# A change to a kernel

A Trainium2 kernel in raw Bass. Each change is traced through the code before it is run; then its result is given, and at the end why.

## The inputs

From the reference program:

~~~python
kernel_name = 'mk_decoder_postln_d2_seqx_r8_f0a696'
~~~

The reference program's inputs, by name, type and shape:

~~~text
x: float32 [2, 256, 256]
ctx_2048: float32 [2, 512, 256]
mask_BxS2_bk0: bool [2, 512]
L0_attn_W_qkv: float32 [768, 256]
L0_attn_W_out: float32 [256, 256]
L0_ffn_gate_w: float32 [8, 256]
L0_ffn_W: float32 [256, 256]
L0_ffn_atoms: float32 [64, 2048]
L0_ffn_expert_atom_weights: float32 [8, 64]
L0_ffn_importance: float32 [8, 2048]
L0_ffn_mask_idx: int32 [2048]
L1_attn_Wq: float32 [256, 256]
L1_attn_Wk: float32 [256, 256]
L1_attn_Wv: float32 [256, 256]
L1_attn_Wo: float32 [256, 256]
L1_xattn_Wq: float32 [256, 256]
L1_xattn_bq: float32 [256]
L1_xattn_Wkv: float32 [256, 512]
L1_xattn_bkv: float32 [512]
L1_xattn_Wp: float32 [256, 256]
L1_xattn_bp: float32 [256]
L1_ffn_w_gate: float32 [256, 64]
L1_ffn_w_shared_up: float32 [256, 128]
L1_ffn_w_shared_down: float32 [64, 256]
L1_ffn_w_up: float32 [64, 256, 64]
L1_ffn_w_down: float32 [64, 32, 256]
~~~

## The kernel

This version passes the check below. Parts that the changes do not touch are left out, as marked.

~~~python
import math
from contextlib import ExitStack
import numpy as np
import concourse.bass as bass
from concourse import mybir
from concourse.alu_op_type import AluOpType as ALU
ACT = mybir.ActivationFunctionType
AX = mybir.AxisListType
F32 = mybir.dt.float32
BF16 = mybir.dt.bfloat16
F16 = mybir.dt.float16
I32 = mybir.dt.int32
# ... lines 13 to 16 left out
P = 128
B, S, D = 2, 256, 256
N = B * S
TT = N // P
DC = D // P
# ... lines 22 to 31 left out
HX, DHX = 16, 16
PAIR = 2 * DHX
KW = 64
E1, HE, HS, TOPK, CAP = 64, 32, 64, 6, 128
EG = P // HE
NG = E1 // EG
# ... lines 38 to 43 left out
UP_PARTS = 8
# ... lines 45 to 47 left out
SHARE = ((2, 6), 9)
# ... lines 49 to 52 left out
def build(nc, t, out):
    with ExitStack() as ctx:
# ... lines 55 to 57 left out
        def sem(name):
            if name not in sems:
                sems[name] = ctx.enter_context(nc.semaphore(name))
            return sems[name]
        ps = ctx.enter_context(nc.psum_tensor("ps", [P, 8 * 512], F32))
        def bank(k, n=1):
            return ps[:, 512 * k:512 * (k + n)]
        x_tok = [sb("x_even", [P, TT, D]), sb("x_odd", [P, TT, D])]
        xT = [sb("xT_even", [P, DC, N]), sb("xT_odd", [P, DC, N])]
# ... lines 67 to 92 left out
        w_router1 = sb("w_router1", [P, DC, E1])
        w_su = sb("w_su", [P, DC, 2 * HS])
        w_sd = sb("w_sd", [HS, D])
        ident = sb("ident", [P, P])
# ... lines 97 to 112 left out
        def carve(where, at, shape, dt=F32, rows=P):
            words = math.prod(shape) * mybir.dt.size(dt) // 4
            assert at + words <= area[where].shape[1], (where, at, shape)
            v = area[where][0:rows, at:at + words]
# ... lines 117 to 141 left out
        atoms = carve("b", 0, [NS], rows=NA)
# ... lines 143 to 170 left out
        rzT1 = carve("b", 13 * N, [P], rows=H1)
# ... lines 172 to 185 left out
        pair_rows = sb("pair_rows", [HX, D])
        rzTx = sb("rzTx", [HX, P])
        attTx = sb("attTx", [P, 2, DC, P])
        kam, ksc, krs = tiny([KT, HX]), tiny([KT, HX]), tiny([KT, HX])
        vam, vsc, vrs, vup = tiny([DC]), tiny([DC]), tiny([DC]), tiny([DC])
        qam, qsc, qrs = tiny([TT, HX]), tiny([TT, HX]), tiny([TT, HX])
        mxx, nbx = tiny([TT * HX]), tiny([TT * HX])
        zx, rzx = tiny([TT, HX]), tiny([TT, HX])
        sx = carve("a", DC * E1 * 2 * HE, [3, B * M])
        pTx = [carve(where, at + k * KT * P // 2, [KT * P], I16)
               for where, at in (("a", DC * E1 * 2 * HE + 3 * B * M), ("b", 26 * N), ("b", 12 * N)) for k in range(2)]
        w_up = carve("a", 0, [DC, 2, E1 * HE])
        w_down = carve("a", DC * E1 * 2 * HE, [NG, D])
        gate1T = carve("b", 0, [N], rows=E1)
        silu = carve("b", N, [2, N])
        gated = carve("b", 18 * N, [AHEAD, N])
        gate_rows = carve("b", 24 * N, [4, N])
        gates_out = nc.dram_tensor("gates_out", (E1, N), F32).ap()
        hidden = carve("b", 5 * N, [2, N])
        shared = carve("b", 7 * N, [N], rows=HS)
        score1 = carve("b", 8 * N, [TT, E1])
        hot = carve("b", 8 * N + TT * E1, [TOPK, E1])
        picked = carve("b", 8 * N + TT * E1 + TOPK * E1, [TT, E1])
        picked_b = carve("b", 8 * N + 2 * TT * E1 + TOPK * E1, [TT, E1], BF16)
        gate1 = carve("b", 8 * N + 3 * TT * E1 + TOPK * E1, [TT, E1])
        base = 8 * N + 4 * TT * E1 + TOPK * E1
        silu_shared = carve("b", base + N, [N], rows=HS)
        top1, idx1, idx1f = tiny([TT, 8]), tiny([TT, 8], U32), tiny([TT, 8])
        sum1, rsum1 = tiny([TT]), tiny([TT])
        def proj(i):
            return bank(6 + i // 2)[:, D * (i % 2):D * (i % 2) + D]
# ... lines 217 to 223 stand in the diff
            return sum(by_scalar(k) == by_act for k in range(u))
        def turned_by_dma(eng, u):
            n = before5(u, False)
            eng.wait_ge(sem(f"turned_{n % PX}"), 16 * (n // PX + 1))
        def px_free(eng, u):
            if by_scalar(u):
                eng.wait_ge(sem("pTx_ps"), before5(u + 1, True))
            else:
                turned_by_dma(eng, u)
        def pTx_free(eng, u):
            if u >= PT:
                eng.wait_ge(sem("ox_ps"), (u - PT) // 2 + 1)
        def pTx_ready(eng, u):
            if by_scalar(u):
                eng.wait_ge(sem("pTx_act"), before5(u + 1, True))
            else:
                turned_by_dma(eng, u)
        items1 = [(i, c, hh, gp) for i in range(TT) for c in range(DC) for hh in range(1 + i % 2) for gp in range(2)]
        first1 = [next(n for n, x in enumerate(items1) if x[0] == i) for i in range(TT)] + [len(items1)]
        def blocks1(n):
            i, c, hh, gp = items1[n]
            nk = 1 + i % 2
            return [(j, b) for j in range(hh * HU // nk, (hh + 1) * HU // nk) for b in range(nk)]
        def scores1(n):
            return bank(2 * (n % 2), 2)
        block = ctx.enter_context(nc.Block())
        def linker(eng, name):
            count = [0]
            def link(ins):
                count[0] += 1
# ... lines 254 to 257 left out
        def _(sp):
# ... lines 259 to 261 left out
            load("xT", xT[0][:].rearrange("p c n -> p (c n)"), t["xT"])
# ... lines 263 to 276 left out
            load("x", x_tok[0][:], t["x"].rearrange("(i p) d -> p i d", p=P))
# ... lines 278 to 291 left out
            load("w_router1", w_router1[:], t["w_router1"].rearrange(two, p=P), of="stage6")
# ... lines 293 to 297 left out
            if STAGES >= 6:
                sp.wait_ge(sem("qTx_ps"), HX // 2)
                flat = w_up.rearrange("p c k h -> p (c k h)")
                part = DC * 2 * E1 * HE // UP_PARTS
                loaded = 0
                for u in range(TT * HX):
                    if not by_scalar(u):
# ... lines 305 to 309 left out
                    if u % 6 == 5 and loaded < UP_PARTS:
                        load("w_up", flat[:, loaded * part:(loaded + 1) * part], t["w_up"][:, loaded * part:(loaded + 1) * part])
                        loaded += 1
                sp.wait_ge(sem("px_ready"), TT * HX)
                sp.wait_ge(sem("ox_ps"), TT * HX // 2)
# ... lines 315 to 318 left out
                for g in range(NG):
                    if g >= 4:
                        sp.wait_ge(sem("hidden_ready"), g - 3)
                    rows = gates_out[EG * g:EG * (g + 1), :].unsqueeze(0).broadcast_to([HE, EG, N])
                    sp.dma_start(gate_rows[:, g % 4, :], rows).then_inc(sem(f"gate_rows_{g % 4}"), 16)
            for i in range(TT):
                sp.wait_ge(sem("x_ready"), nth(STAGES, i))
                sp.dma_start(out[i * P:(i + 1) * P, :], x_tok[STAGES % 2][:, i, :]).then_inc(sem("out_done"), 16)
            sp.wait_ge(sem("out_done"), 16 * TT)
        @block.gpsimd
        def _(pool):
# ... lines 330 to 336 left out
            link(pool.memset(ident[:], 0.0))
            pool.memset(keep_state[:, S:S + 1], 0.0)
            link(select(ident[:], [[-1, P]], 0, 1, ALU.not_equal, 1.0))
# ... lines 340 to 350 left out
            link(pool.memset(pair_rows[:], 1.0))
# ... lines 352 to 362 left out
            link(select(pair_rows[:], [[1, D]], 0, -DHX, ALU.is_ge, 0.0))
            link(select(pair_rows[:], [[-1, D]], DHX - 1, DHX, ALU.is_ge, 0.0))
# ... lines 365 to 370 left out
            def inverse_deviation(n, i):
                pool.wait_ge(sem("var_ready"), nth(n, i))
# ... lines 373 to 375 left out
            def earlier_or_self(g):
# ... lines 377 to 380 left out
                own = slice(GROUP * g, GROUP * (g + 1))
# ... lines 382 to 423 left out
            for n in range(1, STAGES + 1):
# ... lines 425 to 429 left out
                if n == 3:
                    pool.wait_ge(sem("x_ready"), nth(2, TT - 1))
# ... lines 432 to 436 left out
                if n == 5:
                    pool.wait_ge(sem("x_ready"), nth(4, TT - 1))
                    pool.memset(qTx, 0.0).then_inc(sem("qTx_cleared"), 1)
                    pool.wait_ge(sem("in_stage5"), 4 * 16)
                    pool.wait_ge(sem("xT_ps"), nth(4, TT - 1))
                    pool.tensor_tensor(out=x_tok[0][:], in0=x_tok[0][:], in1=bpx[:].unsqueeze(1).broadcast_to([P, TT, D]),
                                       op=ALU.add).then_inc(sem("bias_added"), 1)
                    for u in range(TT * HX):
                        pool.wait_ge(sem("maxx_ready"), u + 1)
# ... lines 446 to 456 left out
                if n == 3 and STAGES > 3:
                    pool.wait_ge(sem("x_ready"), nth(3, TT - 1))
# ... lines 459 to 461 left out
        def _(act):
# ... lines 463 to 472 left out
                               accum_out=later[:, j:j + 1]).then_inc(sem("same_act"), 1)
            def take_keys(k):
                act.wait_ge(sem("kx_ps"), k + 1)
                act.activation(kx[:, k, :], bank(k % 2)[:, 0:D], ACT.Copy).then_inc(sem("kx_out"), 1)
            chunk = iter(range(GROUP, SJ))
            for c in range(DC):
                for m, b in ((0, 0), (1, 2)):
                    act.wait_ge(sem("qkv_ps"), 3 * c + b + 1)
                    act.activation(exp_kq[c][:, m, :], bank(3 * c + b), ACT.Exp)
                    act.activation(relu_kq[c][:, m, :], bank(3 * c + b), ACT.Relu).then_inc(sem("exp_ready"), 1)
                    if (c, m) == (0, 0):
                        act.wait_ge(sem("mixT_ps"), 1)
                        act.activation(mixT, bank(7)[0:NA, 0:E0], ACT.Copy).then_inc(sem("mixT_ready"), 1)
                    if (c, m) != (1, 1):
                        same_entries(next(chunk))
                    if (c, m) == (1, 0):
                        act.wait_ge(sem("in_imp"), 16)
                        act.activation(imp, imp, ACT.Exp, scale=-1.0).then_inc(sem("imp_ready"), 1)
            same_entries(next(chunk))
            act.wait_ge(sem("in_keys"), 3 * 16)
            for v in range(DC * B):
                c, half = divmod(v, B)
                act.wait_ge(sem("vTx_ps"), v + 1)
                act.activation(vTx[:, c, half * M:(half + 1) * M], bank(6 + v % 2), ACT.Identity,
                               bias=bvx[:, c:c + 1]).then_inc(sem("vTx_ready"), 1)
                same_entries(next(chunk))
                if v % 2:
                    same_entries(next(chunk))
            for j in chunk:
                same_entries(j)
# ... lines 503 to 509 stand in the diff
            def stage2():
                for i in range(TT):
                    act.wait_ge(sem("nb2_ready"), i + 1)
                    act.activation(p2[:, i, :], s2[:, i, :], ACT.Exp, bias=nb2[:, i:i + 1], scale=1.0 / 16,
                                   accum_out=z2[:, i:i + 1]).then_inc(sem("p2_ready"), 1)
                    if i:
                        evac2(i - 1)
                evac2(TT - 1)
            def evac2(i):
                act.wait_ge(sem("pT2_ps"), i + 1)
                act.activation(pT2[:, i].rearrange("p k q -> p (k q)"), bank(4 + i % 2), ACT.Copy).then_inc(sem("pT2_ready"), 1)
            def take_kTx(k):
                act.wait_ge(sem("kTx_ps"), k + 1)
                act.activation(kTx[:, :, k * P:(k + 1) * P], bank(4 + k % 2).bitcast(BF16).rearrange("p (c t) -> p c t", c=HX // 2),
                               ACT.Copy).then_inc(sem("kTx_ready"), 1)
            def stage3():
                act.wait_ge(sem("gap0_ready"), 1)
                act.activation(exp0, gap0, ACT.Exp).then_inc(sem("exp0_ready"), 1)
                for k in range(EARLY, KT):
                    take_keys(k)
                for pair in range(E0 // 2):
                    for c in range(DC):
                        act.wait_ge(sem(f"deltas_{c}"), 16)
                        act.activation(delta[:, c, 2 * pair:2 * pair + 2, :],
                                       raw[:, c, :].rearrange("p (r e) -> p e r", e=E0)[:, 2 * pair:2 * pair + 2, :],
                                       ACT.Copy).then_inc(sem("delta_ready"), 1)
                for k in range(KT):
                    take_kTx(k)
            def stage4():
                for c in range(DC):
                    act.wait_ge(sem("qk1_ps"), 2 * c + 2)
                    act.wait_ge(sem("head_sel_ready"), 1)
                    for j in range(HU):
                        a = act.activation(kT1[:, c, j, :], bank(2 * c + 1), ACT.Copy, scale=head_sel[:, j:j + 1])
                    a.then_inc(sem("kT1_ready"), 1)
                for n, (i, c, hh, gp) in enumerate(items1):
                    nk = 1 + i % 2
                    act.wait_ge(sem("max1_ready"), n + 1)
                    if n >= 2:
                        act.wait_ge(sem("pT1_ps"), 2 * (n - 1))
                    heads = [(g, j) for g in (2 * gp, 2 * gp + 1) for j in range(hh * HU // nk, (hh + 1) * HU // nk)]
                    for x, (g, j) in enumerate(heads):
                        h = HU * (c * UC + g) + j
                        a = act.activation(p1[:, n % 2, x * nk * P:(x + 1) * nk * P], scores1(n)[:, x * nk * P:(x + 1) * nk * P],
                                           ACT.Exp, bias=nmx1[:, n % 2, x:x + 1], accum_out=z1[:, i, h:h + 1])
                        if x % (len(heads) // 2) == len(heads) // 2 - 1:
                            a.then_inc(sem("p1_ready"), 1)
            def stage5():
                act.wait_ge(sem("q_rounded"), 1)
                act.activation(qstack.rearrange("p i (h w) -> p (i h) w", w=KW)[:, :, 3 * DHX:KW],
                               qx.rearrange("p i (h d) -> p (i h) d", d=DHX), ACT.Copy).then_inc(sem("qstack_filled"), 1)
                act.wait_ge(sem("qTx_cleared"), 1)
                for c in range(HX // 2):
                    act.wait_ge(sem("qTx_ps"), c + 1)
                    act.activation(qTx[0:KW, c, 0, :], bank(6 + c % 2)[0:KW, 0:N // 2].bitcast(BF16), ACT.Copy).then_inc(sem("qTx_even"), 1)
                for u in range(TT * HX):
                    i, h = unit5(u)
                    act.wait_ge(sem("biasx_ready"), u + 1)
                    if u >= PX:
                        px_free(act, u - PX)
                    act.activation(px[:, u % PX, :], sx[:, u % 3, :], ACT.Exp, bias=nbx[:, u:u + 1],
                                   accum_out=zx[:, i, h:h + 1]).then_inc(sem("px_ready"), 1)
                    if u >= 2 and by_scalar(u - 2):
                        evac_px(u - 2)
                    if u % HX == 4 and i:
# ... lines 575 to 585 stand in the diff
                pTx_free(act, u)
                act.activation(pTx[u % PT], bank(4 + n % 2).bitcast(I16), ACT.Copy).then_inc(sem("pTx_act"), 1)
            def evac_sums(i):
                act.wait_ge(sem("ox_ps"), HX // 2 * (i + 1))
                if i >= 2:
                    act.wait_ge(sem("proj5"), i - 1)
                for c in range(DC):
                    a = act.activation(attTx[:, i % 2, c, :], bank(6 + i % 2)[:, c * P:(c + 1) * P], ACT.Copy,
                                       scale=vup[:, c:c + 1])
                a.then_inc(sem("sumsx_out"), 1)
            def evac_z(i):
                act.wait_ge(sem("rzTx_ps"), i + 1)
# ... lines 598 to 604 stand in the diff
                        act.wait_ge(sem("gated_ready"), g - 1)
                    act.activation(silu[:, g % 2, :], bank(g % 2), ACT.Silu).then_inc(sem("silu_ready"), 1)
                for g in range(4):
                    silu_of(g)
                act.wait_ge(sem("gate1T_ps"), 1)
                act.activation(gate1T, bank(5)[0:E1, :], ACT.Copy).then_inc(sem("gate1T_ready"), 1)
                silu_of(4)
                act.wait_ge(sem("shared_ps"), 1)
                act.activation(silu_shared, bank(4)[HS:2 * HS, :], ACT.Silu).then_inc(sem("silu_shared_ready"), 1)
                for g in range(5, NG):
                    silu_of(g)
            unit = [None, None, stage2, stage3, stage4, stage5, stage6]
            for n in range(1, STAGES + 1):
                if n > 1:
                    unit[n]()
                if n < STAGES:
                    to_xT(n)
        @block.tensor
        def _(pe):
            def dense(dst, lhsT, rhs, start=True, stop=True, **kw):
                for c in range(DC):
                    mm = pe.matmul(dst, lhsT(c), rhs(c), start=start and c == 0, stop=stop and c == DC - 1, **kw)
                return mm
            pe.wait_ge(sem("in_xT"), 16)
            for c in range(DC):
                pe.wait_ge(sem(f"in_w_qkv0_{c}"), 16)
                if c:
                    pe.wait_ge(sem("first_const_ready"), 1)
                    pe.wait_ge(sem("mix_ready"), 1)
                    pe.transpose(bank(7)[0:NA, 0:E0], mix, ident[0:E0, 0:E0]).then_inc(sem("mixT_ps"), 1)
                for k, m in enumerate((1, 2, 0)):
                    dense(bank(3 * c + k), lambda d: w_qkv0[c][:, d, m, :], lambda d: xT[0][:, d, :]).then_inc(sem("qkv_ps"), 1)
# ... lines 637 to 650 left out
                        pe.matmul(bank(3)[:, 3 * E0 * j:3 * E0 * (j + 1)], same[:, m, (j - m) * P:(j - m + 1) * P], w_parts[:, m, :],
                                  start=j == 0, stop=m == j, skip_group_check=True)
                pe.wait_ge(sem("tri_ready"), SJ // GROUP // 2 * (half + 1))
                for j in mine:
                    mm = pe.matmul(bank(3)[:, 3 * E0 * SJ + j:3 * E0 * SJ + j + 1], same_tri[:, j, :], ones_b[:, 0:1],
                                   start=False, stop=True, skip_group_check=True)
                mm.then_inc(sem("summed_ps"), 1)
            pe.wait_ge(sem("in_ctxT"), 16)
            pe.wait_ge(sem("in_keys"), 3 * 16)
            for v in range(DC * B):
                c, half = divmod(v, B)
                if v >= 2:
                    pe.wait_ge(sem("vTx_ready"), v - 1)
                dense(bank(6 + v % 2), lambda d: wkvx[:, d, D + c * P:D + (c + 1) * P],
                      lambda d: ctxT[:, d, half * M:(half + 1) * M]).then_inc(sem("vTx_ps"), 1)
                if v == 2:
                    sum_entries(0)
            pe.wait_ge(sem("exp_ready"), 1)
            pe.wait_ge(sem("phi_ready"), 1)
            def keys(k):
                if k >= 2:
                    pe.wait_ge(sem("kx_out"), k - 1)
                dense(bank(k % 2)[:, 0:D], lambda d: ctxT[:, d, k * P:(k + 1) * P], lambda d: wkvx[:, d, 0:D]).then_inc(sem("kx_ps"), 1)
            pe.wait_ge(sem("vTx_ready"), DC * B)
            pe.wait_ge(sem("in_w_out0"), 16)
            for c in range(DC):
                pe.wait_ge(sem("lin_ready"), c + 1)
                for i in range(TT):
                    mm = pe.matmul(proj(i), lin[:, c, i * P:(i + 1) * P], w_out0[:, c, :], start=c == 0 and i % 2 == 0,
                                   stop=c == DC - 1, skip_group_check=True)
                    if c == DC - 1:
# ... lines 682 to 688 stand in the diff
                        pe.wait_ge(sem("kTx_ready"), KT)
                    if i >= 2:
                        pe.wait_ge(sem("xT_ready"), nth(n, i - 2))
                    for c in range(DC):
                        mm = pe.transpose(bank(4 + i % 2)[:, c * P:(c + 1) * P], x_tok[n % 2][:, i, c * P:(c + 1) * P], ident[:])
                    mm.then_inc(sem("xT_ps"), 1)
            def tile_of(n, i):
                return lambda c: xT[n % 2][:, c, i * P:(i + 1) * P]
            def stage2():
                pe.wait_ge(sem("kx_out"), EARLY)
                transpose_x(1, [0, 1])
                sum_entries(1)
                for i in range(TT):
                    b = i // (TT // B)
                    if 1 <= i < TT - 1:
                        transpose_x(1, [i + 1])
                    pe.wait_ge(sem("xT_ready"), nth(1, i))
                    if i == 3:
                        pe.wait_ge(sem("place_ready"), 2)
                    dense(bank(i), tile_of(1, i), lambda c: ctxT[:, c, b * M:(b + 1) * M]).then_inc(sem("s2_ps"), 1)
                pe.wait_ge(sem("in_ctx"), 16)
                pe.wait_ge(sem("xT_ready"), nth(1, TT - 1))
                for i in range(TT + 1):
                    if i < TT:
                        pe.wait_ge(sem("p2_ready"), i + 1)
                        if i >= 2:
                            pe.wait_ge(sem("pT2_ready"), i - 1)
                        for k in range(MT):
                            mm = pe.transpose(bank(4 + i % 2)[:, k * P:(k + 1) * P], p2[:, i, k * P:(k + 1) * P], ident[:])
                        mm.then_inc(sem("pT2_ps"), 1)
# ... lines 719 to 725 left out
            def stage3():
# ... lines 727 to 729 left out
                for i in range(TT):
                    pe.wait_ge(sem("xT_ready"), nth(2, i))
                    mm = dense(bank(0)[:, E0 * i:E0 * (i + 1)], tile_of(2, i), lambda c: w_router0[:, c, :])
                mm.then_inc(sem("logit0_ps"), 1)
                for i in range(TT):
                    dense(proj(i), tile_of(2, i), lambda c: w_ffn0[:, c, :]).then_inc(sem("proj3"), 1)
# ... lines 736 to 746 left out
                for y in range(TT * E0 // 2):
# ... lines 748 to 751 left out
                    dense(bank(y % 4), tile_of(2, i),
# ... lines 753 to 755 left out
            def stage4():
                pe.wait_ge(sem("in_stage4"), 4 * 16)
                pe.wait_ge(sem("xT_ready"), nth(3, TT - 1))
                for c in range(DC):
                    for k, w in ((0, wq1), (1, wk1)):
                        dense(bank(2 * c + k), lambda d: w[:, d, c * P:(c + 1) * P], lambda d: xT[1][:, d, :]).then_inc(sem("qk1_ps"), 1)
                for i in range(TT):
                    dense(bank(4 + i // 2)[:, D * (i % 2):D * (i % 2) + D], tile_of(3, i), lambda d: wv1[:, d, :]).then_inc(sem("v1_ps"), 1)
# ... lines 764 to 767 left out
                def scores(n):
# ... lines 769 to 772 left out
                    heads = slice(hh * HU // nk, (hh + 1) * HU // nk)
                    for x in range(2):
                        pe.matmul(bank(2 * (n % 2) + x), ident_b[:], window[:, nk - 1, :], start=True, stop=False)
                    for b in range(nk):
                        kt = i - nk + 1 + b
                        for x in range(2):
                            rows = slice(32 * (2 * gp + x), 32 * (2 * gp + x + 1))
                            dst = bank(2 * (n % 2) + x).rearrange("p (j b k) -> p j b k", b=nk, k=P)[:, :, b, :]
                            mm = pe.matmul(dst, qT1[rows, c, i * P:(i + 1) * P], kT1[rows, c, heads, kt * P:(kt + 1) * P],
                                           start=False, stop=b == nk - 1)
                    mm.then_inc(sem("s1_ps"), 1)
                def turn(n):
                    for x in range(2):
# ... lines 786 to 788 left out
                        for y in range(4):
                            mm = pe.transpose(bank(4 + x)[:, y * P:(y + 1) * P], p1[:, n % 2, (4 * x + y) * P:(4 * x + y + 1) * P], ident[:])
# ... lines 791 to 808 left out
                def turn_z(i):
                    pe.wait_ge(sem("rz1_ready"), i + 1)
                    if i:
                        pe.wait_ge(sem("res4_ready"), i)
                    pe.transpose(bank(7)[0:H1, 0:P], rz1[:, i, :], ident[:]).then_inc(sem("rzT1_ps"), 1)
                def spread_z(i):
                    pe.wait_ge(sem("rzT1_ready"), i + 1)
                    for c in range(DC):
                        mm = pe.matmul(bank(7)[:, (1 + c) * P:(2 + c) * P], head_rows[:, c * P:(c + 1) * P], rzT1,
                                       start=True, stop=True)
                    mm.then_inc(sem("zf1_ps"), 1)
                def project(i):
                    pe.wait_ge(sem("att1_ready"), i + 1)
                    dense(bank(7)[:, 0:D], lambda c: attT1[:, i % 2, c, :], lambda c: wo1[:, c, :]).then_inc(sem("proj4"), 1)
# ... lines 823 to 827 left out
                for n in range(len(items1) + 1):
# ... lines 829 to 832 left out
                    for i in range(TT - 1):
                        if n == first1[i + 1] + 1:
                            turn_z(i)
                        if n == first1[i + 1] + 2:
                            spread_z(i)
# ... lines 838 to 841 left out
                turn_z(TT - 1)
                spread_z(TT - 1)
                project(TT - 1)
            def stage5():
                pe.wait_ge(sem("in_stage5"), 4 * 16)
                pe.wait_ge(sem("xT_ready"), nth(4, TT - 1))
                for i in range(TT):
                    dense(bank(i // 2)[:, D * (i % 2):D * (i % 2) + D], tile_of(4, i), lambda d: wqx[:, d, :]).then_inc(sem("qx_ps"), 1)
# ... lines 850 to 863 left out
                units = TT * HX
                def scores(u):
                    i, h = unit5(u)
                    if u >= 2:
                        pe.wait_ge(sem("maxx_ready"), u - 1)
# ... lines 869 to 881 left out
                def apply(m):
# ... lines 883 to 889 left out
                    for k in range(KT):
                        for dst, h, p in two:
                            mm = pe.matmul(dst, ivh[:, k * HX + h, :], p[:, k * P:(k + 1) * P],
                                           start=first and k == 0, stop=not first and k == KT - 1)
                    mm.then_inc(sem("ox_ps"), 1)
                def turn_z(i):
                    pe.wait_ge(sem("rzx_ready"), i + 1)
                    pe.wait_ge(sem("sumsx_out"), i + 1)
                    pe.transpose(bank(6 + i % 2)[0:HX, 0:P], rzx[:, i, :], ident[:]).then_inc(sem("rzTx_ps"), 1)
                def spread_z(i):
                    pe.wait_ge(sem("rzTx_ready"), i + 1)
                    for c in range(DC):
                        mm = pe.matmul(bank(6 + i % 2)[:, D + c * P:D + (c + 1) * P], pair_rows[:, c * P:(c + 1) * P], rzTx[:],
                                       start=True, stop=True)
                    mm.then_inc(sem("zfx_ps"), 1)
                def project(i):
                    pe.wait_ge(sem("attx_ready"), i + 1)
                    dense(bank(6 + i % 2)[:, 0:D], lambda c: attTx[:, i % 2, c, :], lambda c: wpx[:, c, :]).then_inc(sem("proj5"), 1)
                pe.wait_ge(sem("in_stage5"), 4 * 16)
                for u in range(3):
                    scores(u)
                for u in range(units + 3):
                    if u + 3 < units:
                        scores(u + 3)
                    if 1 <= u <= units and by_scalar(u - 1):
                        turn(u - 1)
                    if u > HX and u % HX == 5:
                        turn_z(u // HX - 1)
                    if u > HX and u % HX == 7:
                        spread_z(u // HX - 1)
                    if u > HX and u % HX == 10:
# ... lines 921 to 945 stand in the diff
                for i in range(TT):
                    for k in range(i + 1):
                        mm = pe.matmul(bank(6)[:, E1 * i:E1 * (i + 1)], (tri_b if k == i else ones_b)[:], picked_b[:, k, :],
                                       start=k == 0, stop=k == i)
                mm.then_inc(sem("count_ps"), 1)
                up(4)
                pe.wait_ge(sem("gate1_ready"), 1)
                for i in range(TT):
                    mm = pe.transpose(bank(5)[0:E1, i * P:(i + 1) * P], gate1[:, i, :], ident[:])
                mm.then_inc(sem("gate1T_ps"), 1)
                dense(bank(4), lambda c: w_su[:, c, :], lambda c: xT[1][:, c, :]).then_inc(sem("shared_ps"), 1)
                up(5)
                def down(g):
                    pe.wait_ge(sem("hidden_ready"), g + 1)
                    for i in range(TT):
                        mm = pe.matmul(proj(i), hidden[:, g % 2, i * P:(i + 1) * P], w_down[:, g, :],
                                       start=g == 0 and i % 2 == 0, stop=g == NG - 1, skip_group_check=True)
                        if g == NG - 1:
                            mm.then_inc(sem("proj6"), 1)
                    if g < NG - 1:
                        mm.then_inc(sem("hidden_used"), 1)
                pe.wait_ge(sem("score1_ready"), 1)
                pe.wait_ge(sem("in_w_down"), 16)
                for g in range(NG):
                    down(g)
                    if g == 0:
                        pe.wait_ge(sem("shared_ready"), 1)
                        for i in range(TT):
                            pe.matmul(proj(i), shared[:, i * P:(i + 1) * P], w_sd[:], start=False, stop=False, skip_group_check=True)
                    if g + AHEAD < NG:
# ... lines 976 to 983 left out
        def _(dve):
            link = linker(dve, "dve_chain")
            TS, TTN, STT = dve.tensor_scalar, dve.tensor_tensor, dve.scalar_tensor_tensor
# ... lines 987 to 1006 left out
            def places():
# ... lines 1008 to 1010 left out
                link(STT(out=offset, in0=idx_low, scalar=float(D), in1=idx_high, op0=ALU.mult, op1=ALU.add))
                link(TTN(out=offset, in0=offset, in1=at_trash, op=ALU.subtract))
            def place_entries(half):
                mine = slice(SJ // 2 * half, SJ // 2 * (half + 1))
# ... lines 1015 to 1033 left out
            for c in range(DC):
# ... lines 1035 to 1037 left out
                link(STT(out=phi_k, in0=exp_kq[c][:, 0, :], scalar=1.0, in1=relu_kq[c][:, 0, :], op0=ALU.min, op1=ALU.add))
# ... lines 1039 to 1047 left out
                STT(out=phi_q, in0=exp_kq[c][:, 1, :], scalar=1.0, in1=relu_kq[c][:, 1, :], op0=ALU.min,
# ... lines 1049 to 1061 left out
            def norm_scale(n, i):
                dve.wait_ge(sem("rstd_ready"), nth(n, i))
                TS(x_tok[n % 2][:, i, :], res[:, i, :], meanvar[:, i, 0:1], rstd[:, i:i + 1],
                   ALU.subtract, ALU.mult).then_inc(sem("x_ready"), 1)
# ... lines 1066 to 1074 left out
            def residual1(i):
                projected(1, i)
                dve.wait_ge(sem("in_x"), 16)
                link(STT(out=res[:, i, :], in0=proj(i), scalar=16 ** -0.5, in1=x_tok[0][:, i, :], op0=ALU.mult, op1=ALU.add))
# ... lines 1079 to 1103 left out
            def quantise_values(c):
# ... lines 1105 to 1107 left out
                link(TS(vup[:, c:c + 1], vsc[:, c:c + 1], 1.0 / TINY16, None, ALU.mult))
# ... lines 1109 to 1111 left out
            def residual2(i):
# ... lines 1113 to 1115 left out
                link(STT(out=res[:, i, :], in0=proj(i), scalar=rz2[:, i:i + 1], in1=x_tok[1][:, i, :], op0=ALU.mult, op1=ALU.add))
            def residual(n):
                def add(i):
                    projected(n, i)
                    link(TTN(out=res[:, i, :], in0=proj(i), in1=x_tok[(n - 1) % 2][:, i, :], op=ALU.add))
                return add
            def residual3(i):
# ... lines 1123 to 1125 left out
                link(TTN(out=res[:, i, :], in0=proj(i), in1=x_tok[0][:, i, :], op=ALU.add))
                for y in range(E0 // 2 * i, E0 // 2 * (i + 1)):
                    dve.wait_ge(sem("y_ps"), y + 1)
                    e = 2 * (y % (E0 // 2))
                    link(STT(out=res[:, i, :], in0=bank(y % 4)[:, 0:D], scalar=gate0[:, i, e:e + 1], in1=res[:, i, :],
                             op0=ALU.mult, op1=ALU.add))
                    STT(out=res[:, i, :], in0=bank(y % 4)[:, D:2 * D], scalar=gate0[:, i, e + 1:e + 2], in1=res[:, i, :],
# ... lines 1133 to 1160 left out
            def stage4():
# ... lines 1162 to 1198 left out
                def normalise(i):
                    dve.wait_ge(sem("zf1_ps"), i + 1)
                    dve.wait_ge(sem("sums1_out"), i + 1)
                    a = attT1[:, i % 2].rearrange("p c q -> p (c q)")
                    TTN(out=a, in0=bank(7)[:, P:P + D], in1=a, op=ALU.mult).then_inc(sem("att1_ready"), 1)
                def add(i):
                    dve.wait_ge(sem("proj4"), i + 1)
                    TTN(out=res[:, i, :], in0=bank(7)[:, 0:D], in1=x_tok[1][:, i, :], op=ALU.add).then_inc(sem("res4_ready"), 1)
# ... lines 1207 to 1218 left out
                for n in range(len(items1)):
                    for i in range(TT - 1):
# ... lines 1221 to 1224 left out
                        if n == first1[i + 1] + 3:
                            normalise(i)
# ... lines 1227 to 1240 left out
                normalise(TT - 1)
# ... lines 1242 to 1244 left out
            def stage5():
# ... lines 1246 to 1270 left out
                def maximum(u):
                    dve.wait_ge(sem("sx_ps"), u + 1)
                    i, h = unit5(u)
                    if u >= 3:
                        dve.wait_ge(sem("px_ready"), u - 2)
                    dve.tensor_tensor_reduce(sx[:, u % 3, :], bank(2 * (u % 2), 2), zero[:].broadcast_to([P, B * M]),
                                             qsc[:, i, h:h + 1], LOWEST, ALU.add, ALU.max,
                                             mxx[:, u:u + 1]).then_inc(sem("maxx_ready"), 1)
                def invert_z(i):
                    dve.wait_ge(sem("px_ready"), HX * (i + 1))
                    dve.reciprocal(rzx[:, i, :], zx[:, i, :]).then_inc(sem("rzx_ready"), 1)
                def normalise(i):
                    dve.wait_ge(sem("zfx_ps"), i + 1)
                    a = attTx[:, i % 2].rearrange("p c q -> p (c q)")
                    TTN(out=a, in0=bank(6 + i % 2)[:, D:2 * D], in1=a, op=ALU.mult).then_inc(sem("attx_ready"), 1)
                def add(i):
                    dve.wait_ge(sem("proj5"), i + 1)
                    dve.wait_ge(sem("bias_added"), 1)
                    TTN(out=res[:, i, :], in0=bank(6 + i % 2)[:, 0:D], in1=x_tok[0][:, i, :], op=ALU.add).then_inc(sem("res5_ready"), 1)
                    dve.wait_ge(sem("res5_ready"), i + 1)
                units = TT * HX
                maximum(0)
                maximum(1)
                for u in range(units):
                    if u + 2 < units:
                        maximum(u + 2)
                    if u >= HX:
                        i = u // HX - 1
                        if u % HX == 1:
                            invert_z(i)
                        if u % HX == 9:
                            normalise(i)
                        if u % HX == 11:
                            add(i)
# ... lines 1305 to 1312 stand in the diff
            def stage6():
                dve.wait_ge(sem("score1_ready"), 1)
                ids = iota_row[:, 0:E1].unsqueeze(1).broadcast_to([P, TOPK, E1])
                for i in range(TT):
                    last = dve.max(top1[:, i, :], score1[:, i, :])
                link(last)
                for i in range(TT):
                    last = dve.max_index(idx1[:, i, :], top1[:, i, :], score1[:, i, :])
                link(last)
                link(dve.tensor_copy(idx1f, idx1))
                link(dve.tensor_reduce(sum1, top1[:, :, 0:TOPK], AX.X, ALU.add))
                link(dve.reciprocal(rsum1, sum1))
                def gate(g):
                    dve.wait_ge(sem("silu_ready"), g + 1)
                    TTN(out=gated[:, g % AHEAD, :], in0=bank(2 + g % 2), in1=silu[:, g % 2, :], op=ALU.mult).then_inc(sem("gated_ready"), 1)
                for i in range(TT):
                    link(TTN(out=hot, in0=idx1f[:, i, 0:TOPK].unsqueeze(2).broadcast_to([P, TOPK, E1]), in1=ids, op=ALU.is_equal))
                    link(dve.tensor_reduce(picked[:, i, :], hot.rearrange("p k e -> p e k"), AX.X, ALU.add))
                    dve.tensor_copy(picked_b[:, i, :], picked[:, i, :]).then_inc(sem("picked_ready"), 1)
                    if i % 2 == 0:
                        gate(i // 2)
                link(TTN(out=gate1, in0=picked, in1=score1, op=ALU.mult))
                link(TTN(out=gate1, in0=gate1, in1=rsum1.unsqueeze(2).broadcast_to([P, TT, E1]), op=ALU.mult))
                gate(2)
                gate(3)
                dve.wait_ge(sem("count_ps"), 1)
                flat = gate1.rearrange("p i e -> p (i e)")
                STT(out=flat, in0=bank(6)[:, 0:TT * E1], scalar=float(CAP), in1=flat, op0=ALU.is_le, op1=ALU.mult).then_inc(sem("gate1_ready"), 1)
                gate(4)
                dve.wait_ge(sem("silu_shared_ready"), 1)
                TTN(out=shared, in0=bank(4)[0:HS, :], in1=silu_shared, op=ALU.mult).then_inc(sem("shared_ready"), 1)
# ... lines 1344 to 1363 left out
def _layout(a):
    def rows(v, shape):
# ... lines 1366 to 1370 left out
    return {
        "x": x, "xT": x.T.reshape(DC, P, N).transpose(1, 0, 2).reshape(P, -1), "w_qkv0_0": w_qkv0[0], "w_qkv0_1": w_qkv0[1],
        "w_out0": a["L0_attn_W_out"].T,
        "ctx": ctx, "ctxT": ctx.T, "mask": rows(a["mask_BxS2_bk0"], (B, M)),
        "w_router0": a["L0_ffn_gate_w"].T, "w_ffn0": a["L0_ffn_W"].T, "atoms": a["L0_ffn_atoms"],
        "mix": a["L0_ffn_expert_atom_weights"], "imp": a["L0_ffn_importance"].reshape(E0, SJ, P).transpose(2, 1, 0).reshape(P, -1),
        "idx": idx.reshape(SJ, P).T, "idx_row": rows(idx, (NS,)),
        "wq1": a["L1_attn_Wq"].T, "wk1": a["L1_attn_Wk"].T, "wv1": a["L1_attn_Wv"].T, "wo1": a["L1_attn_Wo"].T,
        "wqx": a["L1_xattn_Wq"], "wkvx": a["L1_xattn_Wkv"], "wpx": a["L1_xattn_Wp"],
        "bqx": rows(a["L1_xattn_bq"], (D,)), "bkx": rows(a["L1_xattn_bkv"][0:D], (D,)),
        "bvx": a["L1_xattn_bkv"][D:2 * D].reshape(DC, P).T, "bpx": rows(a["L1_xattn_bp"], (D,)),
        "w_router1": a["L1_ffn_w_gate"], "w_su": a["L1_ffn_w_shared_up"], "w_sd": a["L1_ffn_w_shared_down"],
        "w_up": a["L1_ffn_w_up"].reshape(NG, EG, DC, P, 2, HE).transpose(3, 2, 4, 0, 5, 1).reshape(P, -1),
        "w_down": a["L1_ffn_w_down"].reshape(NG, EG, HE, D).transpose(0, 2, 1, 3).reshape(E1 * HE, D),
# ... lines 1385 to 1400 left out
~~~

## The check

Each version is built for the chip and then run in the instruction-level simulator with its race detector on. The run must end, and the outputs must be finite and agree with the reference within bounds. A version can fail by a data race, a semaphore race, a deadlock, NaN or inf, wrong values, a read of memory that it has not written, or a refusal by the build. The simulator fills memory that was never written with NaN and refuses most reads of bytes that still belong to an earlier tile. The race detector takes semaphore waits and drains, with what follows from them, as order. Queue order serves between TensorE's matmuls and transposes, except in the row-tile case below; on another engine it does not order a compute instruction's write after an earlier compute instruction's read, whatever the distance. It also counts as data races, when nothing orders them, two engines on one PSUM bank and 32-partition quadrant, reads included; two matmuls from different row tiles of one tiling mode into one bank and quadrant; and two Pool instructions in which different Q7 cores both read or both write the same 16 partitions, the cores being counted from each operand's start partition. A wait on an engine's compute instruction covers its earlier compute instructions. Most reads of SBUF or PSUM bytes last written under another tensor's name are refused, padding included.

## Change 1, to the kernel above

~~~diff
--- before.py
+++ after.py
@@ -217,7 +217,7 @@
         def nth(n, i):
             return TT * (n - 1) + i + 1
         def by_scalar(u):
-            return u % SHARE[1] in SHARE[0]
+            return u % SHARE[1] in SHARE[0] or u >= TT * HX - 2
         def unit5(u):
             return u // HX, HEADS[u % HX]
         def before5(u, by_act):
@@ -503,7 +503,7 @@
             for k in range(EARLY):
                 take_keys(k)
             def to_xT(n):
-                for i in range(TT):
+                for i in range(TT - 1 if n == 5 else 0, TT):
                     act.wait_ge(sem("xT_ps"), nth(n, i))
                     slot = bank(4 + i % 2)[:, 0:D].rearrange("p (c t) -> p c t", c=DC)
                     act.activation(xT[n % 2][:, :, i * P:(i + 1) * P], slot, ACT.Copy).then_inc(sem("xT_ready"), 1)
@@ -575,11 +575,13 @@
                         evac_sums(i - 1)
                     if u % HX == 6 and i:
                         evac_z(i - 1)
-                for u in (TT * HX - 2, TT * HX - 1):
-                    if by_scalar(u):
-                        evac_px(u)
-                evac_sums(TT - 1)
-                evac_z(TT - 1)
+                evac_px(TT * HX - 2)
+                act.wait_ge(sem("rzTx_ps"), TT)
+                act.activation(rzTx[:], bank(6)[0:HX, 0:P], ACT.Copy).then_inc(sem("rzTx_ready"), 1)
+                evac_px(TT * HX - 1)
+                act.wait_ge(sem("zfx_ps"), TT)
+                act.wait_ge(sem("proj5"), TT - 1)
+                act.activation(attTx[:, 0].rearrange("p c q -> p (c q)"), bank(6)[:, D:2 * D], ACT.Copy).then_inc(sem("sumsx_out"), 1)
             def evac_px(u):
                 n = before5(u + 1, True)
                 act.wait_ge(sem("pTx_ps"), n)
@@ -598,7 +600,7 @@
                 act.activation(rzTx[:], bank(6 + i % 2)[0:HX, 0:P], ACT.Copy).then_inc(sem("rzTx_ready"), 1)
             def stage6():
                 act.wait_ge(sem("score1_ps"), 1)
-                act.activation(score1.rearrange("p i e -> p (i e)"), bank(7)[:, 0:TT * E1], ACT.Sigmoid).then_inc(sem("score1_ready"), 1)
+                act.activation(score1.rearrange("p i e -> p (i e)"), bank(3)[:, 0:TT * E1], ACT.Sigmoid).then_inc(sem("score1_ready"), 1)
                 def silu_of(g):
                     act.wait_ge(sem("up_ps"), g + 1)
                     if g >= 2:
@@ -682,7 +684,8 @@
                         mm.then_inc(sem("proj1"), 1)
             for k in range(EARLY):
                 keys(k)
-            def transpose_x(n, tiles=range(TT)):
+            def transpose_x(n, tiles=None):
+                tiles = tiles or range(TT - 1 if n == 5 else 0, TT)
                 for i in tiles:
                     pe.wait_ge(sem("x_ready"), nth(n, i))
                     if n == 3 and i == 0:
@@ -921,25 +924,50 @@
                         project(u // HX - 1)
                     if u % HX == 4 and u > 2 * HX and u < units:
                         pe.wait_ge(sem("res5_ready"), u // HX - 1)
+                    if u == units:
+                        pe.wait_ge(sem("res5_ready"), TT - 1)
+                        pe.wait_ge(sem("rzx_ready"), TT)
+                        pe.transpose(bank(6)[0:HX, 0:P], rzx[:, TT - 1, :], ident[:]).then_inc(sem("rzTx_ps"), 1)
+                    if u == units + 2:
+                        pe.wait_ge(sem("rzTx_ready"), TT)
+                        for c in range(DC):
+                            mm = pe.matmul(bank(6)[:, D + c * P:D + (c + 1) * P], pair_rows[:, c * P:(c + 1) * P], rzTx[:],
+                                           start=True, stop=True)
+                        mm.then_inc(sem("zfx_ps"), 1)
+                        pe.wait_ge(sem("maxx_ready"), units)
+                        for i in range(TT - 1):
+                            route(i)
                     if u >= 4 and u % 2 == 0:
                         apply(u // 2 - 2)
-                turn_z(TT - 1)
-                spread_z(TT - 1)
+                    if u == units - 2:
+                        pe.wait_ge(sem("maxx_ready"), units - 1)
+                        for i in range(TT - 1):
+                            pe.wait_ge(sem("x_ready"), nth(5, i))
+                            for c in range(DC):
+                                mm = pe.transpose(bank(i // 2)[:, D * (i % 2) + c * P:D * (i % 2) + (c + 1) * P],
+                                                  x_tok[1][:, i, c * P:(c + 1) * P], ident[:])
+                            mm.then_inc(sem("xT_ps"), 1)
                 project(TT - 1)
+                pe.wait_ge(sem("in_w_up"), 16 * UP_PARTS)
+                up_part(0, slice(0, (TT - 1) * P))
+            def route(i):
+                if i == 0:
+                    pe.wait_ge(sem("in_stage6"), 3 * 16)
+                pe.wait_ge(sem("xT_ready"), nth(5, i))
+                return dense(bank(3)[:, E1 * i:E1 * (i + 1)], tile_of(5, i), lambda c: w_router1[:, c, :])
+            def up_part(g, tokens):
+                xs = lambda c: xT[1][:, c, tokens]
+                rows = slice(P * g, P * (g + 1))
+                dense(bank(g % 2)[:, tokens], lambda c: w_up[:, c, 0, rows], xs)
+                return dense(bank(2 + g % 2)[:, tokens], lambda c: w_up[:, c, 1, rows], xs)
             def stage6():
-                pe.wait_ge(sem("in_stage6"), 3 * 16)
-                for i in range(TT):
-                    pe.wait_ge(sem("xT_ready"), nth(5, i))
-                    mm = dense(bank(7)[:, E1 * i:E1 * (i + 1)], tile_of(5, i), lambda c: w_router1[:, c, :])
-                mm.then_inc(sem("score1_ps"), 1)
+                route(TT - 1).then_inc(sem("score1_ps"), 1)
                 def up(g):
+                    if g == 1:
+                        pe.wait_ge(sem("score1_ready"), 1)
                     if g >= 2:
                         pe.wait_ge(sem("gated_ready"), g - 1)
-                    xs = lambda c: xT[1][:, c, :]
-                    rows = slice(P * g, P * (g + 1))
-                    dense(bank(g % 2), lambda c: w_up[:, c, 0, rows], xs)
-                    dense(bank(2 + g % 2), lambda c: w_up[:, c, 1, rows], xs).then_inc(sem("up_ps"), 1)
-                pe.wait_ge(sem("in_w_up"), 16 * UP_PARTS)
+                    up_part(g, slice((TT - 1) * P if g == 0 else 0, N)).then_inc(sem("up_ps"), 1)
                 for g in range(4):
                     up(g)
                 pe.wait_ge(sem("picked_ready"), TT)
@@ -1305,8 +1333,17 @@
                             norm_stats(5, i)
                         if u % HX == NORM_AT:
                             norm_scale(5, i)
+                for i in range(TT - 1):
+                    dve.wait_ge(sem("xT_ps"), nth(5, max(i, 1)))
+                    slot = bank(i // 2)[:, D * (i % 2):D * (i % 2) + D].rearrange("p (c t) -> p c t", c=DC)
+                    dve.tensor_copy(xT[1][:, :, i * P:(i + 1) * P], slot).then_inc(sem("xT_ready"), 1)
                 invert_z(TT - 1)
-                normalise(TT - 1)
+                dve.wait_ge(sem("sumsx_out"), TT)
+                dve.wait_ge(sem("ox_ps"), TT * HX // 2)
+                for c in range(DC):
+                    a = STT(out=attTx[:, 1, c, :], in0=bank(7)[:, c * P:(c + 1) * P], scalar=vup[:, c:c + 1], in1=attTx[:, 0, c, :],
+                            op0=ALU.mult, op1=ALU.mult)
+                a.then_inc(sem("attx_ready"), 1)
                 add(TT - 1)
                 norm_stats(5, TT - 1)
                 norm_scale(5, TT - 1)
~~~

### Trace

1. The hunks in order.
 - `by_scalar` adds units 62 and 63. This touches `before5`, banks 4 and 5, `pTx`, `pTx_ps`, `pTx_act` and SP's DMA turns.
 - ACT `to_xT(5)` now handles only tile 3.
 - The ACT tail of stage 5: `evac_px(62)`, copy of `rzTx` from bank 6, `evac_px(63)`, copy of bank 6 columns 256:512 into `attTx[:, 0]`.
 - The ACT sigmoid reads bank 3 instead of bank 7.
 - `transpose_x(5)` handles only tile 3.
 - PE stage 5: transposes of tiles 0 to 2 into banks 0 and 1 at u=62, the last `turn_z` in bank 6 at u=64, spread and `route` (bank 3) at u=66, and a partial `up_part(0)`. Stage 6 finishes these pieces.
 - DVE copies `xT[1]` tiles 0 to 2, then forms `attTx[:, 1]` with STT.

2. Units 62 and 63. 62%9=8 and 63%9=0, so both were DMA units. There are 7+7=14 older scalar units, so n is 15 and 16: banks 5 and 4. The loop condition `1 <= u <= units and by_scalar(u - 1)` issues `turn(62)` at u=63 and `turn(63)` at u=64. SP tests `if not by_scalar(u)`, so neither is turned twice. The six entries of `pTx` suggest PT=6; `pTx_free(62)` and `pTx_free(63)` then want `ox_ps` 29, which is `apply(28)` at u=60. The inner lines of `turn` are left out; the preceding scalar units 56 and 60 (n=13, 14) are evacuated in ACT trips 58 and 62, before these. `apply(31)` would await `pTx_act` 15 and 16 through `pTx_ready`, though its wait lines are left out. The numbering closes.

3. Transposes at u=62. Do banks 0 and 1 still hold scores? Scores 62 used banks 0 and 1, and `maxx_ready` 63 is `maximum(62)`. Scores 63 sit in banks 2 and 3 and DVE may still be reading them there, a different bank. The wait is also an order between any row tiles of the scores and the full-height transposes.
 The three `then_inc` give `xT_ps` 17, 18, 19, one per tile. DVE awaits 18, 18, 19 through `nth(5, max(i, 1))`, so it never reads bank 0 while PE still writes tile 1 there. Reading bank 0 during the write of bank 1 is legal.

4. Can the wait on `x_ready` 19 at u=62 deadlock? It needs `norm_scale(5,2)` in DVE trip 48+NORM_AT, at most 63. `add(2)` needs `proj5` 3, issued at PE u=58. `maximum(63)` needs `scores(63)`, issued at PE u=60, and `px_ready` 61. ACT trips up to 63 need older turns, and `evac_px(60)` needs `turn(60)` at u=61 and `ox_ps` 28 from u=58. Nothing visible needs PE beyond u=62. Some Pool lines are left out, but its loop advances on `maxx_ready`, which reaches 64. No cycle.

5. `xT_ready` now has two incrementing engines. ACT made 1 to 16; PE waited for `nth(4,3)`=16 before stage 5, and DVE's 17 follows a PE increment made after that. ACT's 20 follows `xT_ps` 20, which follows `x_ready` 20, a DVE instruction issued after 19; the PE wait for 19 in `route(2)` also precedes that transpose. The increments are totally ordered, so no wait can be met by the wrong one.
 The writes to `xT[1]` follow its stage 4 PE readers, which the wait on `xT_ps` covers. No later printed reader appears in stage 5.

6. The last normalisation, PE u=64. Is bank 6 free? `res5_ready` 3 says `add(2)` has read it; `rzx_ready` 4 says `invert_z(3)` wrote `rzx`. DVE gets there after its copies, whose `xT_ps` 19 came at u=62, and after `px_ready` 64. ACT's px work does not wait for u=64. The transpose writes bank 6 rows 0:16, and increments `rzTx_ps` to 4 (three from u=21, 37, 53).
 ACT first does `evac_px(62)`, satisfied by u=63, then copies `rzTx`. The earlier `rzTx` readers were the PE spread at u=55, covered by the wait on 4. Then `evac_px(63)` needs `pTx_ps` 16, from before the block at u=64. PE reaches u=66 on `rzTx_ready` 4 and writes bank 6 only after ACT has read it.

7. Could ACT and PE wait on one another at u=66? PE increments `zfx_ps` before `apply(31)`; ACT finishes `evac_px(63)` before waiting on `zfx_ps` 4. The order works both ways.
 ACT then writes `attTx[:, 0]`: `proj5` 3 shows `project(2)` has read it, and `normalise(2)` precedes that. It reads bank 6 while PE writes only banks 3 and 7. `sumsx_out` becomes 4.

8. The DVE STT. It waits for `sumsx_out` 4 and `ox_ps` 32, so bank 7 is complete. One input is PSUM and one SBUF, legal by the Trainium skill's PSUM page, which allows one PSUM tensor input on VectorE. The target `attTx[:, 1]` was last read by `project(1)`; DVE has since waited for `proj5` 3 in `add(2)`. `vup` was written under `link`; its inner lines are left out, but ACT too has long consumed it before `sumsx_out` 4, and that chain orders DVE as well.
 The arithmetic is sum × vup × spread reciprocal, with bank 6 column 256+128c+q matching `(c q)`. This equals the old two-step product. The increment on the second STT covers the first. `project(3)` reads slot 3%2=1 and writes bank 7 after `attx_ready` 4.

9. `route`. Bank 3 held half of scores 63; `maxx_ready` 64 frees it. `in_stage6` is loaded early, before SP's stage 5 loop. Tiles 0 to 2 fill columns 0:192 and `route(3)` fills 192:256 in stage 6. Does its start flag destroy the others? The Trainium skill, on PSUM, says `first_mm` clears bits over the bank, not data, and the earlier groups are finished. Values stay.

10. `up_part(0, 0:384)`. Bank 0 was read by DVE before `xT_ready` 18, and bank 2 by `maximum(63)`. `route(2)` has already waited for 19, so `xT[1]` columns 0:384 exist. `w_up` has eight parts, all issued by SP trip 47, and 128 is awaited. Stage 6 adds columns 384:512 after `route(3)` waited for 20, then increments `up_ps` once. Bank 3 is wanted next by `up(1)`: the new wait `score1_ready` 1 puts it after the sigmoid. Bank 1 was released by DVE's tile 2 copy.

11. Tile 3 transpose goes to bank 5. `evac_px(62)` read bank 5 as n=15. ACT issues it before `evac_px(63)` and before the final `sumsx_out`, which PE sees through `attx_ready` 4. Hence it is complete even without the hidden `apply` lines. Bank 4's last read is ordered the same way before `shared_ps`.
 The `tiles or range(...)` form leaves explicit lists intact, and `range(3, 4)` is nonempty. `route` and `up_part` are defined before `stage5` is called.

12. Area reuse: `w_down` still waits for `px_ready` 64 and `ox_ps` 32; `score1` is still written after `route(3)`, hence after all stage 5 PE work. Bank 6 is next written by the count matmuls, after ACT's final read through `project(3)`. Bank 7 is next written by `down(0)`, after `add(3)` on the way to `x_ready` 20.

13. No fault was found. The riskiest new access is the reuse of bank 6 for the last reciprocal while bank 7 still accumulates; `pe.wait_ge(sem("res5_ready"), TT - 1)` closes it. The second risk, bank 3 reused by `up(1)`, is closed by the wait on `score1_ready`. Residual doubt lies in left-out lines of `turn` and Pool. The forecast is a pass.

Verdict before the run: it passes the check (chance of passing: 86 in 100).

### Result

The version passed the check. It also gave the right result on a Trainium2 chip.

## Why change 1 passed

A near version failed with a data race:

~~~text
PsumBankConflict: PSUM bank conflict (core 0): DVE READ(ps) and the earlier PE WRITE(ps) both use PSUM bank 0, partitions 0-31, and nothing orders them: the earlier instruction is PE instruction #1644 and engine DVE is only synchronized with PE instructions through #1642.
Prior Instruction I-3524 :  PE Matmult out=[dt.float32@ps_set+384:[[4096, 128], [1, 128]]] in=[dt.float32@ident_set:[[128, 128], [1, 128]], dt.float32@x_odd_set+384:[[1024, 128], [1, 128]]] start_tensor_calc=True stop_tensor_calc=True is_transpose=True tile_size=(128, 128) tile_position=(0, 0)  update:S[xT_ps]++1
[cut]
~~~

From that version to this one:

~~~diff
--- before.py
+++ after.py
@@ -601,5 +601,5 @@
             def stage6():
                 act.wait_ge(sem("score1_ps"), 1)
-                act.activation(score1.rearrange("p i e -> p (i e)"), bank(6)[:, 0:TT * E1], ACT.Sigmoid).then_inc(sem("score1_ready"), 1)
+                act.activation(score1.rearrange("p i e -> p (i e)"), bank(3)[:, 0:TT * E1], ACT.Sigmoid).then_inc(sem("score1_ready"), 1)
                 def silu_of(g):
                     act.wait_ge(sem("up_ps"), g + 1)
@@ -935,4 +935,5 @@
                                            start=True, stop=True)
                         mm.then_inc(sem("zfx_ps"), 1)
+                        pe.wait_ge(sem("maxx_ready"), units)
                         for i in range(TT - 1):
                             route(i)
@@ -948,5 +949,4 @@
                             mm.then_inc(sem("xT_ps"), 1)
                 project(TT - 1)
-                pe.wait_ge(sem("maxx_ready"), units)
                 pe.wait_ge(sem("in_w_up"), 16 * UP_PARTS)
                 up_part(0, slice(0, (TT - 1) * P))
@@ -955,5 +955,5 @@
                     pe.wait_ge(sem("in_stage6"), 3 * 16)
                 pe.wait_ge(sem("xT_ready"), nth(5, i))
-                return dense(bank(6)[:, E1 * i:E1 * (i + 1)], tile_of(5, i), lambda c: w_router1[:, c, :])
+                return dense(bank(3)[:, E1 * i:E1 * (i + 1)], tile_of(5, i), lambda c: w_router1[:, c, :])
             def up_part(g, tokens):
                 xs = lambda c: xT[1][:, c, tokens]
@@ -964,4 +964,6 @@
                 route(TT - 1).then_inc(sem("score1_ps"), 1)
                 def up(g):
+                    if g == 1:
+                        pe.wait_ge(sem("score1_ready"), 1)
                     if g >= 2:
                         pe.wait_ge(sem("gated_ready"), g - 1)
@@ -1333,5 +1335,5 @@
                             norm_scale(5, i)
                 for i in range(TT - 1):
-                    dve.wait_ge(sem("xT_ps"), nth(5, i))
+                    dve.wait_ge(sem("xT_ps"), nth(5, max(i, 1)))
                     slot = bank(i // 2)[:, D * (i % 2):D * (i % 2) + D].rearrange("p (c t) -> p c t", c=DC)
                     dve.tensor_copy(xT[1][:, :, i * P:(i + 1) * P], slot).then_inc(sem("xT_ready"), 1)
~~~

The version holds because each bank reused early is released first. The place where the near version broke is bank 0. At `u == units - 2` PE transposes tiles 0 and 1 into its two halves, one `xT_ps` increment per tile, and DVE then copies them out. `dve.wait_ge(sem("xT_ps"), nth(5, max(i, 1)))` makes DVE's first wait 18 instead of 17, so tile 1's transposes have finished before DVE reads tile 0's half. Tile 2 goes to bank 1, so the wait of 18 needs nothing more.

The near version waited with `nth(5, i)`. Its message names a DVE READ of `ps` in bank 0 and a PE transpose, output at `ps_set+384`, input `x_odd_set+384`. That is bank 0, tile 1, c=1, the instruction carrying the `xT_ps` increment. DVE was synchronized only through #1642, before the named #1644. Disjoint columns do not help. The deciding rule, in the message and on the PSUM page, is that two engines may not use one bank and 32-partition quadrant unordered.

The near version also put `route` in bank 6. The printed part of its message does not report that, so this run does not settle whether that was a fault.

The trace in hindsight. The forecast was right. Step 3 decided it: it gave the increments 17, 18, 19 and the waits 18, 18, 19, and named the hazard that the near version's run then showed. Step 13 ranked bank 6 and bank 3 as the riskiest places and left bank 0 out, though bank 0 is where the neighbour failed.

Recounting the `xT_ready` values, the scalar units (14 before 62) and the `rzTx_ps` trips 21, 37, 53.

Step 2 rested on a guessed PT and left-out lines of `turn` and `apply`; steps 4 and 8 leaned on left-out lines too. The pass settles these doubts for the simulator, and the chip run gave the right result.

To carry over. When several PE tiles share one PSUM bank and quadrant and another engine drains them, check that its first wait covers the last PE write into that bank, not only the tile being read, unless PE waits for that engine's read before its later writes there.
